# A change to a kernel

A Trainium2 kernel in raw Bass. Each change is traced through the code before it is run; then its result is given, and at the end why.

## The inputs

The reference program's inputs, by name, type and shape:

~~~text
x: float32 [2, 2048, 512]
ctx_1024: float32 [2, 128, 512]
mask_Bx1x1xS2_ik0: int32 [2, 1, 1, 128]
L0_xattn_W_out: float32 [512, 512]
L0_ffn_proj_w: float32 [6, 512]
L0_ffn_anchors: float32 [6, 6]
L0_ffn_routing_temp: float32 []
L0_ffn_w1: float32 [6, 512, 256]
L0_ffn_w2: float32 [6, 256, 512]
~~~

## The kernel

This version passes the check below. Parts that the changes do not touch are left out, as marked.

~~~python
from contextlib import ExitStack
import concourse.bass as bass
from concourse import mybir
ALU = mybir.AluOpType
ACT = mybir.ActivationFunctionType
AX = mybir.AxisListType
F32 = mybir.dt.float32
F32R = mybir.dt.float32r
U32 = mybir.dt.uint32
I32 = mybir.dt.int32
P = 128
HEADS, HD = 16, 32
EXPERTS, HID = 6, 256
LN_EPS = 1e-5
QUANT_TEMP = 0.3
MASKED = 1e20
def xattn_moe(nc, x, ctx_in, mask, w_out, proj_w, anchors, routing_temp, w1, w2, out):
    batches, seq, emb = x.shape
    keys = ctx_in.shape[1]
    kchunks = emb // P
    hpg = P // HD
    blk = 4 * P
    nblk = batches * seq // blk
    ntile = nblk * 4
    blk_per_batch = seq // blk
    scale = float(emb) ** -0.5
# ... lines 27 to 56 left out
    with ctx:
        ctx.enter_context(nc.allow_non_contiguous_dma(reason="one mask value to a partition"))
        base = -(-nc.sbuf_base // 64) * 64
        cursor = [base]
        def size_of(shape):
            n = 4
            for s in shape[1:]:
                n *= s
            return -(-n // 64) * 64
# ... lines 66 to 69 left out
        ident = sb("ident", [P, P])
# ... lines 71 to 75 left out
        earlier = sb("earlier", [P, P])
# ... lines 77 to 98 left out
        xin = sb("xin", [P, 4, emb])
        qT2 = sb("qT2", [P, kchunks, blk])
        xn = sb("xn", [P, 2, emb])
        w2L_base = cursor[0]
        kfT = sb("kfT", [P, batches, kchunks, P])
# ... lines 104 to 106 left out
        selT = sb("selT", [P, batches, kchunks, P], F32R)
# ... lines 108 to 119 left out
        qT, prob = [qT0, qT1, qT2], [prob0, prob1]
        less = sb("less", [P, blk])
        nmax = sb("nmax", [P, 2, 4, HEADS])
        st1 = sb("st1", [P, 4, 6])
        mv1 = sb("mv1", [P, 4, 2])
        vare1 = sb("vare1", [P, 4, 1])
        rstd1 = sb("rstd1", [P, 4, 1])
        mrs1 = sb("mrs1", [P, 4, 1])
        nmr1 = sb("nmr1", [P, 4, 1])
        att_end = cursor[0]
        atL = sb("atL", [P, 2, kchunks, blk], F32R)
        x2_base = cursor[0]
# ... lines 132 to 137 left out
        woH = sb("woH", [P, kchunks, emb], F32R)
        woL = sb("woL", [P, kchunks, emb], F32R)
# ... lines 140 to 166 left out
        spare = cursor[0]
        maski = sb("maski", [P, batches, 1], I32)
        m01 = sb("m01", [P, batches, 1])
        bias = sb("bias", [P, batches, 1])
# ... lines 171 to 173 left out
        un01 = sb("un01", [P, batches, 1])
        pickk = sb("pickk", [P, batches, 1])
        pjraw = sb("pjraw", [EXPERTS, emb])
        cursor[0] = att_end
        kmask = sb("kmask", [P, batches, emb])
# ... lines 179 to 184 stand in the diff
        w1L = sb("w1L", [P, EXPERTS, kchunks, HID], F32R)
        w2L = sb("w2L", [P, EXPERTS, halves, emb], F32R)
        w1H = sb("w1H", [P, EXPERTS, kchunks, HID], F32R)
        w2H = sb("w2H", [P, EXPERTS, halves, emb], F32R)
        cursor[0] = spare
# ... lines 190 to 210 left out
        assert cursor[0] <= nc.sbuf_usable_end
        cursor[0] = att_end
# ... lines 213 to 217 left out
        assert cursor[0] <= x2_base
        cursor[0] = x2_base
        x2t = sb("x2t", [P, RX, emb])
        assert cursor[0] <= mid_base
        cursor[0] = mid_base
        xg = sb("xg", [P, 4, emb])
        ysb = sb("ysb", [P, 2, emb])
        assert cursor[0] <= turned_base
        cursor[0] = turned_base
        yg = sb("yg", [P, RY, 2, emb])
        assert cursor[0] <= exp_end
# ... lines 229 to 235 stand in the diff
        B_LIST = 5
        def out_bank(n, t):
            return I_OUT if n < INSIDE else B_OUT + t
        def t2_bank(n):
# ... lines 240 to 243 left out
        B_X, B_UP, B_H, B_Y = 0, 2, 4, 6
        def sem(name):
            return ctx.enter_context(nc.semaphore(name))
        def sems(name, n):
            return [sem(f"{name}{k}") for k in range(n)]
        s_key, s_load = sem("s_key"), sem("s_load")
        s_ident, s_const, s_row1 = sem("s_ident"), sem("s_const"), sem("s_row1")
        s_set, s_gap = sem("s_set"), sem("s_gap")
        s_kmask, s_cnt, s_pickb, s_pickd, s_kfill, s_selk = (
            sem("s_kmask"), sem("s_cnt"), sem("s_pickb"), sem("s_pickd"), sem("s_kfill"), sem("s_selk"))
        s_ktr, s_kT, s_kftr, s_kfT, s_seltr, s_selT = (
            sem("s_ktr"), sem("s_kT"), sem("s_kftr"), sem("s_kfT"), sem("s_seltr"), sem("s_selT"))
        s_woT, s_woH, s_woL = sem("s_woT"), sem("s_woH"), sem("s_woL")
        s_pjT, s_pj = sem("s_pjT"), sem("s_pj")
        s_pool, s_dve = sem("s_pool"), sem("s_dve")
        x_in = sems("x_in", 4)
# ... lines 260 to 266 stand in the diff
        pv_done, sums_ready, den_done, rec_done, newton_done, less_done, raw_done, at_done = (
            sem("pv_done"), sem("sums_ready"), sem("den_done"), sem("rec_done"), sem("newton_done"), sem("less_done"),
            sem("raw_done"), sem("at_done"))
        xr_in, atH_done, atL_done = sems("xr_in", 4), sem("atH_done"), sem("atL_done")
        out_ready, add_done = sem("out_ready"), sem("add_done")
        st2_done, mv2_done, rs2_done, xn2_done = sem("st2_done"), sem("mv2_done"), sem("rs2_done"), sem("xn2_done")
        nmr2_done, zp_ready, zp_done = sem("nmr2_done"), sem("zp_ready"), sem("zp_done")
        t2_ready, t2_done = sem("t2_ready"), sem("t2_done")
        x2_out = sems("x2_out", 2)
        th = sem("th")
        z_ready, q_done, rt, qa_done, ldif_done, lexp_done, wsel_done, slot_done, w_done = (
            sem("z_ready"), sem("q_done"), sem("rt"), sem("qa_done"), sem("ldif_done"), sem("lexp_done"), sem("wsel_done"),
            sem("slot_done"), sem("w_done"))
        sel_done, pl, pl_ready, used_done, place_done, share_done, scattered = (
            sem("sel_done"), sem("pl"), sem("pl_ready"), sem("used_done"), sem("place_done"), sem("share_done"),
            [sems(f"scattered{p}_", 4) for p in range(2)])
        s_zero, pad_zero, s_pos, tb, pad_ready, tab_done = sem("s_zero"), sem("pad_zero"), sem("s_pos"), sem("tb"), sem("pad_ready"), sem("tab_done")
        wr_in, wH_done, wL_done = sems("wr_in", 2 * EXPERTS), sem("wH_done"), sem("wL_done")
        xg_in = sems("xg_in", 4)
        xt_ready, xh_done, xl_done = sem("xt_ready"), sem("xh_done"), sem("xl_done")
        up_ready, gel_done, ht_ready, hh_done, hl_done = (
            sem("up_ready"), sem("gel_done"), sem("ht_ready"), sem("hh_done"), sem("hl_done"))
        y_ready, yc_done, ya_done, y_out = sem("y_ready"), sem("yc_done"), sem("ya_done"), sems("y_out", 2)
        lst_done, lst_turned, yrow_done = sem("lst_done"), sem("lst_turned"), sem("yrow_done")
        yg_in, x2t_in, o_out = sems("yg_in", RY), sems("x2t_in", RD), sems("o_out", RD)
        half_done, cmb_done = sem("half_done"), sem("cmb_done")
        block = ctx.enter_context(nc.Block())
        def after(eng, semaphore, count):
            if not isinstance(count, int) or count > 0:
                eng.wait_ge(semaphore, count)
        def apart(eng, tick):
            eng.sem_inc(tick, 1)
        def live(v, n):
            return not isinstance(v, int) or 0 <= v < n
        L_LOAD, L_STAT, L_XN, L_XT, L_TOK, L_MT, L_KEY, L_PV, L_DIV = -3, -1, 0, 1, 5, 9, 10, 11, 12
        L_SPLIT, L_MID = L_DIV + 1, L_DIV + 5
        L_ROWS, L_T2 = L_MID - 2, 1
        S_LAST = L_MID + 4 * INSIDE - 1
        def token_bank(h):
            return B_MX + h
        def rows_twice(s):
            return rows_turned(s)[1] == 2
        def unit(v):
            return v // kchunks, v % kchunks
        def batch_of(n):
            return n // blk_per_batch
        def attention_loop(body):
            for s in range(L_LOAD, S_LAST + 1):
                body(s)
        def quarter(s):
            return (s - L_MID) // 4, (s - L_MID) % 4
        def rows_turned(s):
            w = s - L_MID - 4 - L_T2
            return w, 1 if s < S_LAST else 2
        S_END = L_KEY + ntile
# ... lines 322 to 345 left out
        assert TABLE + 4 < TPI * (T1 // TPI) and L_DN + ONE_Y > TABLE + 4
# ... lines 347 to 356 left out
            s = TILES_OF[0] + 9 + c
            return s if s < SLOTS and TILES_OF[c // 4] < tiles else None
# ... lines 359 to 365 stand in the diff
            for b in range(batches):
                sp.dma_start(maski[:, b, :], mask[b, 0, :, :].rearrange("a k -> k a")).then_inc(s_key, 16)
            def setup():
                sp.dma_start(woraw[:], w_out.rearrange("(c p) d -> p c d", p=P)).then_inc(s_load, 16)
                sp.dma_start(pjraw[:], proj_w).then_inc(s_load, 16)
                sp.dma_start(anc[:], anchors.partition_broadcast(P)).then_inc(s_load, 16)
                sp.dma_start(temp[:], routing_temp.partition_broadcast(P)).then_inc(s_load, 16)
# ... lines 373 to 394 left out
            def attention(s):
                if s == L_KEY + 4 * (nblk - 2):
                    sp.wait_ge(xn_done, ntile)
                    sp.wait_ge(xt1_ready, ntile)
                    sp.wait_ge(sc_ready, hpg * 4 * (nblk - 2))
                    for e in range(EXPERTS):
                        load_w1(e)
                if s == L_KEY + 4 * (nblk - 1):
                    sp.wait_ge(mx_ready, ntile)
                    sp.wait_ge(sc_ready, hpg * 4 * (nblk - 1))
                    sp.wait_ge(mt_ready, nblk)
                    for e in range(4):
                        load_w2(e)
                if s == S_END:
                    sp.wait_ge(sc_ready, hpg * ntile)
                    for e in range(4, EXPERTS):
                        load_w2(e)
                w = s - L_LOAD
                if live(w, ntile):
                    n, t = w // 4, w % 4
                    after(sp, xn_done, w - 3)
                    sp.dma_start(xin[:, t, :], x_t[n, t, :, :]).then_inc(x_in[t], 16)
                if s == 0:
                    setup()
                if s == L_ROWS:
                    sp.wait_ge(at_done, 1)
                w = s - L_ROWS
                if live(w, ntile):
                    load_row(w // 4, w % 4)
                w = s - L_MID
                if live(w, ntile):
                    store_rows(w // 4, w % 4)
                if s == S_LAST:
                    for w in range(S_LAST + 1 - L_ROWS, ntile):
                        load_row(w // 4, w % 4)
# ... lines 430 to 494 left out
        def _(pool):
            nc.gpsimd.memset(ident[:], 0.0).then_inc(s_ident, 1)
            pool.wait_ge(s_ident, 1)
            nc.gpsimd.affine_select(out=ident[:], in_=ident[:], compare_op=ALU.not_equal, fill=1.0, base=0,
# ... lines 499 to 505 left out
            nc.gpsimd.memset(selk[:], 0.0).then_inc(s_row1, 1)
            nc.gpsimd.memset(nmhl[:], 0.0).then_inc(s_row1, 1)
            pool.wait_ge(s_row1, 2)
            for g in range(kchunks):
                rows_g = selk[:, :, g, :].rearrange("p b (h r) -> p b h r", h=hpg)[:, :, :, 2 * g:2 * g + 2]
                nc.gpsimd.memset(rows_g, 1.0).then_inc(s_row1, 1)
            ones_at = nmhl[:].rearrange("p n t (h r) -> p (n t h) r", h=hpg)[:, :, R_BIAS:R_BIAS + 2]
            nc.gpsimd.memset(ones_at, 1.0).then_inc(s_row1, 1)
# ... lines 514 to 520 stand in the diff
                    pool.wait_ge(s_gap, 3)
                    for c in range(kchunks):
# ... lines 523 to 535 stand in the diff
                    nc.gpsimd.iota(rank01[:], pattern=[[1, 2]], base=0, channel_multiplier=0,
                                   allow_small_or_imprecise_dtypes=True).then_inc(s_pos, 1)
                    nc.gpsimd.iota(used[:, 0, :], pattern=[[region, EXPERTS]], base=0, channel_multiplier=0,
                                   allow_small_or_imprecise_dtypes=True).then_inc(s_pos, 1)
                    nc.gpsimd.memset(nextexp[:], 1.0).then_inc(s_pos, 1)
                    pool.wait_ge(s_pos, 8)
                    wraps = nextexp[:].rearrange("p (c e) -> p c e", e=EXPERTS)[:, :, 0:1]
                    nc.gpsimd.memset(wraps, 1.0 - EXPERTS).then_inc(s_pos, 1)
                    pool.wait_ge(s_pos, 9)
                    nc.gpsimd.memset(nextexp[:, 0:1], 0.0).then_inc(s_pos, 1)
            def row_factors(n):
                if live(n, nblk):
# ... lines 548 to 550 left out
                    nc.gpsimd.tensor_scalar(vare2[:], mv2[:, :, 1:2], LN_EPS, None, ALU.add).then_inc(rs2_done, 1)
# ... lines 552 to 565 left out
            def attention(s):
# ... lines 567 to 648 left out
        def _(act):
            nc.scalar.preload_act_table_set("natural_log_exp_and_others")
            for b in range(batches):
# ... lines 652 to 670 stand in the diff
                    nc.scalar.activation(projT[:, :, 0:EXPERTS],
                                         ps[:, B_WT, 0:kchunks * EXPERTS].rearrange("p (k e) -> p k e", k=kchunks),
                                         ACT.Copy).then_inc(s_pj, 1)
            def normalise(n, t):
                if live(n, nblk):
                    act.wait_ge(nmr2_done, n + 1)
                    act.wait_ge(x2_out[n % 2], 64 * (n // 2 + 1))
                    nc.scalar.activation(x2[:, n % 4, t, :], x2[:, n % 4, t, :], ACT.Identity, bias=nmr2[:, t, :],
                                         scale=rstd2[:, t, :]).then_inc(xn2_done, 1)
            def rows_out(n, t):
                if live(n, nblk):
                    act.wait_ge(t2_ready, 4 * n + t + 1)
                    after(act, zp_ready, n)
                    nc.scalar.activation(x2T[:, t, :, :],
                                         ps[:, t2_bank(n), :].rearrange("p (k t) -> p k t", k=kchunks), ACT.Copy)\
                      .then_inc(t2_done, 1)
            def upper(z, e):
                wH, wL = (w1H, w1L) if z == 0 else (w2H, w2L)
                act.wait_ge(wr_in[EXPERTS * z + e], 16)
                act.wait_ge(sc_ready, hpg * ntile)
# ... lines 691 to 696 left out
                nc.scalar.activation(wH[:, e, :, :], wL[:, e, :, :].bitcast(F32), ACT.Copy).then_inc(wH_done, 1)
            def logits_part(n):
                if live(n, nblk):
                    act.wait_ge(zp_ready, n + 1)
                    after(act, z_ready, n)
                    nc.scalar.activation(zpart[:], ps[:, z_bank(n), :], ACT.Copy).then_inc(zp_done, 1)
            def squash(n):
                if live(n, nblk):
                    act.wait_ge(z_ready, n + 1)
                    after(act, qa_done, n)
                    nc.scalar.activation(qr[:], ps[:, z_bank(n), 0:4 * 6].rearrange("p (t d) -> p t d", t=4), ACT.Exp if n + 2 < INSIDE else ACT.Tanh,
                                         scale=(2.0 if n + 2 < INSIDE else 1.0) / QUANT_TEMP).then_inc(q_done, 1)
            def exponentials(n):
                if live(n, nblk):
# ... lines 711 to 716 stand in the diff
                if live(u, ntile):
                    n, g = unit(u)
                    act.wait_ge(at_done, u + 1)
                    after(act, out_ready, 4 * (n - 1))
                    nc.scalar.activation(atH[:, n % 2, g, :], atT[:, u % 2, :], ACT.Copy).then_inc(atH_done, 1)
                v = s - L_KEY
                if live(v, ntile):
                    for h in range(hpg):
# ... lines 725 to 730 stand in the diff
                    act.wait_ge(xt1_ready, w + 1)
# ... lines 732 to 737 stand in the diff
                        rows_out(w // 4, w % 4)
                if (s - L_MT) % kchunks == 0 and live((s - L_MT) // kchunks, nblk):
                    n = (s - L_MT) // kchunks
                    act.wait_ge(mt_ready, n + 1)
                    after(act, sc_ready, hpg * kchunks * (n - 1))
                    nc.scalar.activation(mT[:, n % 2, :], ps[:, B_MT, :], ACT.Copy).then_inc(mt_done, 1)
                d = s - L_PV
                if live(d, ntile):
# ... lines 746 to 749 left out
                    nc.scalar.activation(rden[:, d % 2, :], rden[:, d % 2, :], ACT.Exp, scale=-1.0).then_inc(rec_done, 1)
# ... lines 751 to 754 left out
                if q == 2:
                    squash(i - 2)
# ... lines 757 to 770 stand in the diff
                if q == 1:
                    logits_part(i - 2)
                if q == 3:
# ... lines 774 to 780 stand in the diff
            for e in UPPER_LAST:
                upper(*e)
            def experts(i):
                for k in range(TPI):
# ... lines 785 to 793 left out
                    if live(w, tiles):
                        act.wait_ge(xt_ready, w + 1)
                        after(act, up_ready, w - 1)
                        nc.scalar.activation(xgH[:, p, :, :], ps[:, B_X + p, :].rearrange("p (k t) -> p k t", k=kchunks),
                                             ACT.Copy).then_inc(xh_done, 1)
# ... lines 799 to 804 left out
                    if live(w, tiles):
                        act.wait_ge(ht_ready, w + 1)
                        after(act, y_ready, w - 1)
                        nc.scalar.activation(hH[:, p, :, :], ps[:, B_H + p, 0:HID].rearrange("p (j t) -> p j t", j=halves),
                                             ACT.Copy).then_inc(hh_done, 1)
                    w, p, n = tl(i, k, L_DN)
                    if live(w, tiles) and w >= BY_ACT:
                        act.wait_ge(y_ready, w + 1)
                        after(act, y_out[p], 16 * n)
                        nc.scalar.activation(ysb[:, p, :], ps[:, y_bank(w, p), :], ACT.Copy).then_inc(ya_done, 1)
# ... lines 815 to 819 left out
        def _(dve):
            dve.wait_ge(s_key, 16 * (1 + batches))
            chain = [0]
            def link(ins):
# ... lines 824 to 829 stand in the diff
            link(nc.vector.tensor_scalar(bias[:], m01[:], -1.0, MASKED, ALU.add, ALU.mult))
            link(nc.vector.tensor_scalar(un01[:], m01[:], -1.0, 1.0, ALU.mult, ALU.add))
            dve.wait_ge(s_cnt, 1)
            link(nc.vector.scalar_tensor_tensor(pickk[:], ps[:, B_CNT, 0:batches].unsqueeze(2), 0.0, m01[:],
                                                ALU.is_equal, ALU.mult))
            link(nc.vector.scalar_tensor_tensor(eff[:], ps[:, B_CNT, batches:2 * batches].unsqueeze(2), 0.0, bias[:],
# ... lines 836 to 841 stand in the diff
            for b in range(batches):
                rows_b = selk[:, b, :, :].rearrange("p g (h r) -> p (g h) r", h=hpg)
                nc.vector.tensor_copy(rows_b[:, :, R_BIAS:R_BIAS + 1], bhi[:, b, :].unsqueeze(1).to_broadcast([P, HEADS, 1]))\
# ... lines 845 to 873 stand in the diff
                                            axis=AX.X, op=ALU.max, negate=True).then_inc(mx_done, 1)
            RT = 7
            def tanh(n):
                def link(ins, k):
                    ins.then_inc(th, 1)
                    dve.wait_ge(th, 3 * n + k)
                link(nc.vector.tensor_scalar(qr[:], qr[:], 1.0, None, ALU.add), 1)
                link(nc.vector.reciprocal(qr[:], qr[:]), 2)
                link(nc.vector.tensor_scalar(qr[:], qr[:], -2.0, 1.0, ALU.mult, ALU.add), 3)
# ... lines 883 to 885 left out
            def router_logits(n):
# ... lines 887 to 899 left out
                nc.vector.tensor_tensor(ldif[:], lgs[:], lmax[:].unsqueeze(2).to_broadcast([P, 4, EXPERTS]),
                                        ALU.subtract).then_inc(ldif_done, 1)
# ... lines 902 to 928 left out
            def shares_rows(n):
# ... lines 930 to 937 left out
                nc.vector.tensor_reduce(place[:, 4 * n:4 * n + 4, :], pslot[:].rearrange("p k t e -> p t k e"),
                                        axis=AX.X, op=ALU.add).then_inc(slot_done, 1)
# ... lines 940 to 942 left out
            def shares_gates(n):
# ... lines 944 to 952 left out
                nc.vector.tensor_reduce(share[:, 4 * n:4 * n + 4, :], pwgt[:].rearrange("p k t e -> p t k e"),
                                        axis=AX.X, op=ALU.add).then_inc(share_done, 1)
# ... lines 955 to 1030 left out
            def rows_to_tiles():
# ... lines 1032 to 1041 left out
                tabled(nc.vector.tensor_tensor(change[:, 1:n], flat[:, 1:n], flat[:, 0:n - 1], ALU.subtract))
            def rows_of_tokens(n):
                if live(n, nblk):
# ... lines 1045 to 1049 left out
                    tabled(nc.vector.tensor_reduce(moved[:], within[:], axis=AX.X, op=ALU.add))
                    nc.vector.tensor_tensor(y_row[:, 4 * n:4 * n + 4, :].rearrange("p t k -> p (t k)"), mine, moved[:], ALU.add)                      .then_inc(yrow_done, 1)
# ... lines 1052 to 1054 left out
                nc.vector.tensor_copy(tab_col[0:1, L_DN + at:L_DN + at + n], ps[0:1, bank, P:P + n]).then_inc(tab_done, 1)
            def lower(z, e):
                wH, wL = (w1H, w1L) if z == 0 else (w2H, w2L)
# ... lines 1058 to 1079 stand in the diff
                    choices(i - 2)
                if live(v, ntile):
                    maxima(v, TOKEN_ORDER)
                if q == 0 and live(i - 3, nblk):
                    shares_rows(i - 3)
                if q == 1 and live(i - 3, nblk):
# ... lines 1086 to 1091 stand in the diff
                    after(dve, less_done, d - 1)
                    nc.vector.tensor_tensor(newton[:, d % 2, :], ps[:, B_DEN, :], rden[:, d % 2, :], ALU.mult)\
                      .then_inc(newton_done, 1)
# ... lines 1095 to 1106 left out
                if s == S_LAST:
                    shares(i - 2)
                if (i, q) == (blk_per_batch + 2, 3):
# ... lines 1110 to 1116 stand in the diff
                if t == 3:
                    moments(INSIDE)
                for e in LOWER_LAST[t]:
                    lower(*e)
            def put_together(c):
# ... lines 1122 to 1124 left out
                nc.vector.scalar_tensor_tensor(x, yg[:, c % RY, 0, :], share[:, c, 0:1], x, ALU.mult, ALU.add).then_inc(half_done, 1)
                dve.wait_ge(half_done, c + 1)
                nc.vector.scalar_tensor_tensor(x, yg[:, c % RY, 1, :], share[:, c, 1:2], x, ALU.mult, ALU.add).then_inc(cmb_done, 1)
            def experts(i):
                for k in range(TPI):
# ... lines 1130 to 1133 left out
                    if live(w, tiles):
                        dve.wait_ge(xh_done, w + 1)
                        nc.vector.tensor_tensor(xgL[:, p, :, :], ps[:, B_X + p, :].rearrange("p (k t) -> p k t", k=kchunks),
                                                xgH[:, p, :, :], ALU.subtract).then_inc(xl_done, 1)
                    w, p, n = tl(i, k, L_HT)
                    if live(w, tiles):
                        dve.wait_ge(hh_done, w + 1)
                        nc.vector.tensor_tensor(hL[:, p, :, :], ps[:, B_H + p, 0:HID].rearrange("p (j t) -> p j t", j=halves),
                                                hH[:, p, :, :], ALU.subtract).then_inc(hl_done, 1)
# ... lines 1143 to 1172 left out
        def _(pe):
            mm = nc.tensor.matmul
# ... lines 1175 to 1177 left out
            mm(ps[:, B_CNT, 0:batches], earlier[:], m01[:].rearrange("p b z -> p (b z)"), start=True, stop=True)
            mm(ps[:, B_CNT, batches:2 * batches], allones[:], m01[:].rearrange("p b z -> p (b z)"), start=True, stop=True)\
                .then_inc(s_cnt, 1)
            for b in range(batches):
                pe.wait_ge(s_kmask, b + 1)
                for g in range(kchunks):
                    last = nc.tensor.transpose(ps[:, B_KT + b, g * P:(g + 1) * P], kmask[:, b, g * P:(g + 1) * P], ident[:])
                last.then_inc(s_ktr, 1)
# ... lines 1186 to 1197 stand in the diff
                    for g in range(kchunks):
# ... lines 1199 to 1241 stand in the diff
                b = batch_of(n)
                after(pe, exp_done, hpg * v)
                i, q = quarter(v + L_KEY - 1)
                if q == 1 and live(i - 2, nblk):
                    pe.wait_ge(zp_done, i - 1)
                if q == 2 and live(i - 2, nblk):
# ... lines 1248 to 1253 stand in the diff
                pe.wait_ge(mt_done, n + 1)
                for h in range(hpg):
                    r = h * HD
                    mm(ps[:, B_SC + h, :], kT[r:r + HD, b, g, :], qT[n % 3][r:r + HD, g, :], start=True, stop=False)
                for h in range(hpg):
                    r = h * HD
                    mm(ps[:, B_SC + h, :], selT[r:r + R_BIAS + 2, b, g, :], mT[r:r + R_BIAS + 2, n % 2, :], start=False, stop=True)\
                        .then_inc(sc_ready, 1)
            def project(n, t):
                if live(n, nblk):
# ... lines 1264 to 1268 left out
                    elif t == 0:
                        pe.wait_ge(exp_done, hpg * ntile)
                        pe.wait_ge(qT_done, ntile)
# ... lines 1272 to 1276 left out
                    for g in range(kchunks):
                        mm(o, h[:, g, :], woH[:, g, :], start=(g == 0), stop=False)
                        mm(o, h[:, g, :], woL[:, g, :], start=False, stop=False)
                        last = mm(o, l[:, g, :], woH[:, g, :], start=False, stop=(g == kchunks - 1))
                    last.then_inc(out_ready, 1)
            def rows_transposed(n, t):
                if live(n, nblk):
# ... lines 1284 to 1289 left out
                    for c in range(kchunks):
                        last = nc.tensor.transpose(ps[:, t2_bank(n), c * P:(c + 1) * P], x2[:, n % 4, t, c * P:(c + 1) * P],
                                                   ident[:])
                    last.then_inc(t2_ready, 1)
            def logits_part(n):
                if live(n, nblk):
# ... lines 1296 to 1300 left out
                    for c in range(kchunks):
                        last = mm(ps[c * HD:(c + 1) * HD, z_bank(n), :], projT[:, c, :], x2T[:, :, c, :], start=True, stop=True)
                    last.then_inc(zp_ready, 1)
            def logits(n):
                if live(n, nblk):
                    pe.wait_ge(zp_done, n + 1)
                    after(pe, used_done, n)
                    for t in range(4):
                        last = mm(ps[:, z_bank(n), t * EXPERTS:(t + 1) * EXPERTS], zpart[:, t * P:(t + 1) * P], fold[:],
                                  start=True, stop=True)
                    last.then_inc(z_ready, 1)
            def prefix(n):
                if live(n, nblk):
# ... lines 1314 to 1319 left out
                    for t in range(4):
                        last = mm(ps[:, b, PL0 + (t + 1) * EXPERTS:PL0 + 5 * EXPERTS].rearrange("p (t e) -> p t e", e=EXPERTS),
                                  allones[:].bitcast(F32R), sel[:, t:t + 1, :].bitcast(F32R).to_broadcast([P, 4 - t, EXPERTS]), start=False, stop=(t == 3))
                    last.then_inc(pl_ready, 1)
            def turn_list(bank, count):
                pe.wait_ge(lst_done, count)
                for z in range(2):
                    last = nc.tensor.transpose(ps[0:1, bank, z * P:(z + 1) * P], lst[:, z:z + 1], ident[:])
                last.then_inc(lst_turned, 1)
            def attention(s):
                k = s - L_KEY
                def unit_left(heads):
                    if live(k, ntile):
                        pe.wait_ge(exp_done, hpg * k + heads)
                if live(k, ntile):
                    scores_by_key(k)
                a = s - L_TOK
                if live(a, ntile):
                    scores_by_token(a)
                w = s - L_XT
                if live(w, ntile):
                    pe.wait_ge(xn_done, w + 1)
                    after(pe, qT_done, w)
                    unit_left(B_XT + 1)
# ... lines 1344 to 1349 stand in the diff
                    unit_left(I_T2 + 1)
                    rows_transposed(w // 4, w % 4)
                if (s - L_MT) % kchunks == 0 and live((s - L_MT) // kchunks, nblk):
                    n = (s - L_MT) // kchunks
                    pe.wait_ge(nml_done, n + 1)
                    unit_left(B_MT + 1)
                    for t in range(4):
                        last = nc.tensor.transpose(ps[:, B_MT, t * P:(t + 1) * P], nmhl[:, n % 2, t, :], ident[:])
                    last.then_inc(mt_ready, 1)
                v = s - L_PV
                if live(v, ntile):
                    pe.wait_ge(exp_done, hpg * (v + 1))
                    if live(a, ntile):
                        pe.wait_ge(mx_done, hpg * a + TOKEN_ORDER.index(B_DEN - B_MX) + 1)
                    after(pe, newton_done, v)
                    for h in range(hpg):
                        last = mm(ps[h * HD:(h + 1) * HD, B_DEN, :], ones[:], prob[v % 2][:, h, :], start=True, stop=True)
                    last.then_inc(sums_ready, 1)
# ... lines 1368 to 1375 left out
                if i >= 0:
                    unit_left(I_OUT + 1)
# ... lines 1378 to 1381 left out
                if live(v, ntile):
                    b, g = batch_of(unit(v)[0]), unit(v)[1]
                    if live(a, ntile):
                        pe.wait_ge(mx_done, hpg * a + TOKEN_ORDER.index(B_NUM - B_MX) + 1)
                    after(pe, raw_done, v)
                    for h in range(hpg):
                        c = g * P + h * HD
                        last = mm(ps[h * HD:(h + 1) * HD, B_NUM, :], ctok[:, b, c:c + HD], prob[v % 2][:, h, :],
                                  start=True, stop=True)
                    last.then_inc(pv_done, 1)
# ... lines 1392 to 1398 stand in the diff
            pe.wait_ge(mx_done, hpg * ntile)
            pe.wait_ge(tab_done, 2)
# ... lines 1401 to 1404 left out
            def experts(i):
# ... lines 1406 to 1409 left out
                for k in range(TPI):
# ... lines 1411 to 1419 left out
                    if live(w, tiles):
# ... lines 1421 to 1423 left out
                        for c in range(kchunks):
                            last = nc.tensor.transpose(ps[:, B_X + p, c * P:(c + 1) * P], xg[:, r, c * P:(c + 1) * P], ident[:])
                        last.then_inc(xt_ready, 1)
# ... lines 1427 to 1430 left out
                    if live(w, tiles):
# ... lines 1432 to 1435 left out
                        for c in range(kchunks):
# ... lines 1437 to 1439 left out
                            last = mm(o, xgH[:, p, c, :], w1l[:, cols], start=False, stop=(c == kchunks - 1))
                        last.then_inc(up_ready, 1)
                    w, p, n = tl(i, k, L_HT)
                    if live(w, tiles):
                        pe.wait_ge(gel_done, w + 1)
                        after(pe, hl_done, w - 1)
                        for c in range(halves):
                            last = nc.tensor.transpose(ps[:, B_H + p, c * P:(c + 1) * P], gel[:, p, c * P:(c + 1) * P], ident[:])
                        last.then_inc(ht_ready, 1)
                    w, p, n = tl(i, k, L_DN)
                    if live(w, tiles):
# ... lines 1451 to 1459 left out
                        for c in range(halves):
# ... lines 1461 to 1463 left out
                            last = mm(o, hH[:, p, c, :], w2l[:, cols], start=False, stop=(c == halves - 1))
# ... lines 1465 to 1489 left out
~~~

## The check

Each version is built for the chip and then run in the instruction-level simulator with its race detector on. The run must end, and the outputs must be finite and agree with the reference within bounds. A version can fail by a data race, a semaphore race, a deadlock, NaN or inf, wrong values, a read of memory that it has not written, or a refusal by the build. The simulator fills memory that was never written with NaN and refuses most reads of bytes that still belong to an earlier tile.

## Change 1, to the kernel above

~~~diff
--- before.py
+++ after.py
@@ -179,6 +179,8 @@
         kfill = sb("kfill", [P, batches, emb])
         pickb = sb("pickb", [P, batches, P])
         selk = sb("selk", [P, batches, kchunks, P])
+        assert cursor[0] <= x2_base + size_of([P, 4, emb])
+        cursor[0] = x2_base + 3 * size_of([P, 4, emb])
         woraw = sb("woraw", [P, kchunks, emb])
         assert cursor[0] <= mid_base
         cursor[0] = w1L_base
@@ -229,7 +231,7 @@
         ps = ctx.enter_context(nc.psum_tensor("ps", [P, 8, 512], F32))
         B_SC, B_XT, B_MT, B_MX, B_NUM, B_DEN = 0, 0, 3, 4, 6, 7
         TOKEN_ORDER = (3, 2, 0, 1)
-        B_CNT, B_SEL, B_WT, B_FILL, B_KT = 2, 2, 2, 4, 6
+        B_CNT, B_SEL, B_WT, B_FILL, B_KT = 2, 2, 1, 4, 6
         B_OUT = 0
         INSIDE, I_OUT, I_T2, I_Z = nblk - 1, 2, 1, 3
         B_LATE = 7
@@ -260,7 +262,7 @@
         st_done, mv_done = sem("st_done"), sem("mv_done")
         rstd_done, xn_done = sem("rstd_done"), sem("xn_done")
         xt1_ready, qT_done = sem("xt1_ready"), sem("qT_done")
-        mx_ready, mx_done = sem("mx_ready"), sem("mx_done")
+        mx_half, mx_ready, mx_done = sem("mx_half"), sem("mx_ready"), sem("mx_done")
         nmh_done, nml_done = sem("nmh_done"), sem("nml_done")
         mt_ready, mt_done = sem("mt_ready"), sem("mt_done")
         sc_ready, exp_done = sem("sc_ready"), sem("exp_done")
@@ -359,7 +361,8 @@
         def puts(s):
             return [c for c in range(ntok) if put_slot(c) == s]
         N_SETUP_LOADS = 4
-        WT0 = 2
+        WT0 = L_KEY
+        SOON = L_KEY - L_TOK
         @block.sync
         def _(sp):
             sp.dma_start(ctok[:], ctx_in.rearrange("b k d -> k b d")).then_inc(s_key, 16)
@@ -514,7 +517,7 @@
             pool.wait_ge(s_const, 1)
             pool.wait_ge(s_row1, 3 + kchunks)
             def setup(s):
-                if s == 1:
+                if s == 4:
                     nc.gpsimd.memset(ones[:], 1.0).then_inc(s_gap, 1)
                     nc.gpsimd.memset(projT[:], 0.0).then_inc(s_gap, 1)
                     nc.gpsimd.memset(fold[:], 0.0).then_inc(s_gap, 1)
@@ -523,13 +526,13 @@
                         nc.gpsimd.affine_select(out=fold[:], in_=fold[:], compare_op=ALU.not_equal, fill=1.0, base=-HD * c,
                                                 pattern=[[-1, EXPERTS]], channel_multiplier=1).then_inc(s_gap, 1)
                         pool.wait_ge(s_gap, 4 + c)
-                if s == 2:
+                if s == 5:
                     nc.gpsimd.memset(tri[:], 0.0).then_inc(s_const, 1)
                     pool.wait_ge(s_const, 2)
                     nc.gpsimd.affine_select(out=tri[:], in_=tri[:], compare_op=ALU.is_ge, fill=1.0, base=0,
                                             pattern=[[-1, EXPERTS], [1, EXPERTS]], channel_multiplier=0).then_inc(s_const, 1)
                     nc.gpsimd.memset(zeros[:], 0.0).then_inc(s_zero, 1)
-                if s == 3:
+                if s == 6:
                     nc.gpsimd.memset(sel[:, 4, :], 0.0).then_inc(s_pos, 1)
                     nc.gpsimd.iota(slotno[:], pattern=[[0, 1]], base=0, channel_multiplier=1,
                                    allow_small_or_imprecise_dtypes=True).then_inc(s_pos, 1)
@@ -652,19 +655,21 @@
                 act.wait_ge(s_ktr, b + 1)
                 nc.scalar.activation(kT[:, b, :, :], ps[:, B_KT + b, :].rearrange("p (g k) -> p g k", g=kchunks), ACT.Copy)\
                   .then_inc(s_kT, 1)
-            for b in range(batches):
-                act.wait_ge(s_kftr, b + 1)
-                nc.scalar.activation(kfT[:, b, :, :], ps[:, B_FILL + b, :].rearrange("p (g k) -> p g k", g=kchunks), ACT.Copy)\
-                  .then_inc(s_kfT, 1)
-            for b in range(batches):
-                act.wait_ge(s_seltr, b + 1)
-                nc.scalar.activation(selT[:, b, :, :], ps[:, B_SEL + b, :].rearrange("p (g k) -> p g k", g=kchunks), ACT.Copy)\
-                  .then_inc(s_selT, 1)
+            def filled_keys():
+                for b in range(batches):
+                    act.wait_ge(s_kftr, b + 1)
+                    nc.scalar.activation(kfT[:, b, :, :], ps[:, B_FILL + b, :].rearrange("p (g k) -> p g k", g=kchunks), ACT.Copy)\
+                      .then_inc(s_kfT, 1)
+            def selectors():
+                for b in range(batches):
+                    act.wait_ge(s_seltr, b + 1)
+                    nc.scalar.activation(selT[:, b, :, :], ps[:, B_SEL + b, :].rearrange("p (g k) -> p g k", g=kchunks), ACT.Copy)\
+                      .then_inc(s_selT, 1)
             def setup(s):
                 c = s - WT0
                 if 0 <= c < kchunks:
                     act.wait_ge(s_woT, c + 1)
-                    nc.scalar.activation(woH[:, c, :], ps[:, B_WT + c % 2, :], ACT.Copy).then_inc(s_woH, 1)
+                    nc.scalar.activation(woH[:, c, :], ps[:, B_WT, :], ACT.Copy).then_inc(s_woH, 1)
                 if c == kchunks:
                     act.wait_ge(s_pjT, 1)
                     act.wait_ge(s_gap, 3)
@@ -711,6 +716,14 @@
                     act.wait_ge(ldif_done, n + 1)
                     after(act, wsel_done, n)
                     nc.scalar.activation(lexp[:], ldif[:], ACT.Exp).then_inc(lexp_done, 1)
+            def rows_normalised(w):
+                if live(w, ntile):
+                    n, t = w // 4, w % 4
+                    act.wait_ge(rstd_done, 4 * w + 4)
+                    act.wait_ge(x_in[t], 16 * (n + 1))
+                    after(act, xt1_ready, w - 1)
+                    nc.scalar.activation(xn[:, w % 2, :], xin[:, t, :], ACT.Identity, bias=nmr1[:, t, :],
+                                         scale=rstd1[:, t, :]).then_inc(xn_done, 1)
             def attention(s):
                 i, q = quarter(s)
                 u = s - L_SPLIT
@@ -725,6 +738,8 @@
                         act.wait_ge(sc_ready, hpg * v + h + 1)
                         after(act, pv_done, v - 1)
                         nc.scalar.activation(prob[v % 2][:, h, :], ps[:, B_SC + h, :], ACT.Exp, scale=scale).then_inc(exp_done, 1)
+                if 0 < s < 4:
+                    rows_normalised(s - L_XN)
                 w = s - L_XT
                 if live(w, ntile):
                     n, t = w // 4, w % 4
@@ -732,6 +747,7 @@
                     after(act, sc_ready, hpg * kchunks * (n - 2))
                     nc.scalar.activation(qT[n % 3][:, :, t * P:(t + 1) * P],
                                          ps[:, B_XT, :].rearrange("p (k t) -> p k t", k=kchunks), ACT.Copy).then_inc(qT_done, 1)
+                setup(s)
                 if q != 1:
                     w = rows_turned(s)[0]
                     if live(w, ntile):
@@ -757,14 +773,12 @@
                 w = s - L_MID - 4
                 if live(w, ntile):
                     normalise(w // 4, w % 4)
-                w = s - L_XN
-                if live(w, ntile):
-                    n, t = w // 4, w % 4
-                    act.wait_ge(rstd_done, 4 * w + 4)
-                    act.wait_ge(x_in[t], 16 * (n + 1))
-                    after(act, xt1_ready, w - 1)
-                    nc.scalar.activation(xn[:, w % 2, :], xin[:, t, :], ACT.Identity, bias=nmr1[:, t, :],
-                                         scale=rstd1[:, t, :]).then_inc(xn_done, 1)
+                if not 0 < s < 4:
+                    rows_normalised(s - L_XN)
+                if s == 3:
+                    filled_keys()
+                if s == L_TOK:
+                    selectors()
                 if rows_twice(s):
                     w = rows_turned(s)[0] + 1
                     rows_out(w // 4, w % 4)
@@ -774,7 +788,6 @@
                     exponentials(i - 2)
                 for e in UPPER_STEP.get(s, ()):
                     upper(*e)
-                setup(s)
             attention_loop(attention)
             for t in range(4):
                 normalise(INSIDE - 1, t)
@@ -824,6 +837,14 @@
                 chain[0] += 1
                 ins.then_inc(s_set, 1)
                 dve.wait_ge(s_set, chain[0])
+            def statistics(w):
+                n, t = w // 4, w % 4
+                dve.wait_ge(x_in[t], 16 * (n + 1))
+                after(dve, mv_done, w - 3)
+                nc.vector.bn_stats(st1[:, t, :], xin[:, t, :]).then_inc(st_done, 1)
+                dve.wait_ge(st_done, w + 1)
+                after(dve, rstd_done, 4 * (w - 3))
+                nc.vector.bn_aggr(mv1[:, t, :], st1[:, t, :]).then_inc(mv_done, 1)
             link(nc.vector.tensor_scalar(m01[:], maski[:], 0.0, None, ALU.not_equal))
             for b in range(batches):
                 nc.vector.tensor_scalar(kmask[:, b, :], ctok[:, b, :], m01[:, b, :], None, ALU.mult).then_inc(s_kmask, 1)
@@ -836,6 +857,8 @@
                                                 ALU.is_gt, ALU.mult))
             for b in range(batches):
                 nc.vector.tensor_scalar(pickb[:, b, :], allones[:], pickk[:, b, :], None, ALU.mult).then_inc(s_pickb, 1)
+            statistics(0)
+            statistics(1)
             link(nc.vector.tensor_copy(bhi[:].bitcast(F32R), eff[:]))
             link(nc.vector.tensor_tensor(blo[:].bitcast(F32R), eff[:], bhi[:], ALU.subtract))
             dve.wait_ge(s_row1, 2 + kchunks)
@@ -845,29 +868,36 @@
                   .then_inc(s_selk, 1)
                 nc.vector.tensor_copy(rows_b[:, :, R_BIAS + 1:R_BIAS + 2], blo[:, b, :].unsqueeze(1).to_broadcast([P, HEADS, 1]))\
                   .then_inc(s_selk, 1)
-            def fill_keys():
-                for b in range(batches):
-                    dve.wait_ge(s_pickd, b + 1)
-                    nc.vector.scalar_tensor_tensor(kfill[:, b, :], ps[:, B_FILL + b, :], un01[:, b, :], kmask[:, b, :],
-                                                   ALU.mult, ALU.add).then_inc(s_kfill, 1)
+            statistics(2)
+            for b in range(batches):
+                dve.wait_ge(s_pickd, b + 1)
+                nc.vector.scalar_tensor_tensor(kfill[:, b, :], ps[:, B_FILL + b, :], un01[:, b, :], kmask[:, b, :],
+                                               ALU.mult, ALU.add).then_inc(s_kfill, 1)
+            statistics(3)
             def setup(s):
-                if s == 0:
-                    fill_keys()
                 if s == WT0 + 2:
                     dve.wait_ge(s_load, 16 * N_SETUP_LOADS)
                     link(nc.vector.tensor_scalar(tclip[:], temp[:], 0.1, None, ALU.max))
                     link(nc.vector.reciprocal(tinv[:], tclip[:]))
-                c = s - WT0 - 1
+                c = s - WT0
                 if 0 <= c < kchunks:
                     dve.wait_ge(s_woH, c + 1)
-                    nc.vector.tensor_tensor(woL[:, c, :], ps[:, B_WT + c % 2, :], woH[:, c, :], ALU.subtract).then_inc(s_woL, 1)
+                    nc.vector.tensor_tensor(woL[:, c, :], ps[:, B_WT, :], woH[:, c, :], ALU.subtract).then_inc(s_woL, 1)
                 if c == kchunks:
                     dve.wait_ge(s_const, 3)
                     link(nc.vector.tensor_scalar(thr[:], tri[:], -1e-37, None, ALU.mult))
             def maxima(v, heads):
                 n, g = unit(v)
+                after(dve, nml_done, n - 1)
+                if v < SOON:
+                    for k in range(2):
+                        dve.wait_ge(mx_ready if k else mx_half, v + 1)
+                        nc.vector.tensor_reduce(nmax[:, n % 2, 2 * k:2 * k + 2, g * hpg:(g + 1) * hpg].rearrange("p t h -> p h t"),
+                                                ps[:, B_MX:B_MX + hpg, 2 * k * P:2 * (k + 1) * P]
+                                                .rearrange("p h (t k) -> p h t k", t=2),
+                                                axis=AX.X, op=ALU.max, negate=True).then_inc(mx_done, hpg // 2)
+                    return
                 dve.wait_ge(mx_ready, v + 1)
-                after(dve, nml_done, n - 1)
                 for h in heads:
                     nc.vector.tensor_reduce(nmax[:, n % 2, :, g * hpg + h],
                                             ps[:, token_bank(h), :].rearrange("p (t k) -> p t k", t=4),
@@ -1058,22 +1088,18 @@
                 dve.wait_ge(wH_done, EXPERTS * z + e + 1)
                 nc.vector.tensor_tensor(wL[:, e, :, :], wL[:, e, :, :].bitcast(F32), wH[:, e, :, :], ALU.subtract)\
                   .then_inc(wL_done, 1)
-            def attention(s):
-                d = s - L_DIV
+            def raw_product(d):
                 if live(d, ntile):
                     dve.wait_ge(rec_done, d + 1)
                     dve.wait_ge(pv_done, d + 1)
                     after(dve, at_done, d - 1)
                     nc.vector.tensor_tensor(raw[:, d % 2, :], ps[:, B_NUM, :], rden[:, d % 2, :], ALU.mult).then_inc(raw_done, 1)
+            def attention(s):
+                if s >= L_MID + 1:
+                    raw_product(s - L_DIV)
                 w = s - L_STAT
-                if live(w, ntile):
-                    n, t = w // 4, w % 4
-                    dve.wait_ge(x_in[t], 16 * (n + 1))
-                    after(dve, mv_done, w - 3)
-                    nc.vector.bn_stats(st1[:, t, :], xin[:, t, :]).then_inc(st_done, 1)
-                    dve.wait_ge(st_done, w + 1)
-                    after(dve, rstd_done, 4 * (w - 3))
-                    nc.vector.bn_aggr(mv1[:, t, :], st1[:, t, :]).then_inc(mv_done, 1)
+                if live(w, ntile) and w >= 4:
+                    statistics(w)
                 v = s - L_TOK
                 i, q = quarter(s)
                 if q == 3 and live(i - 2, nblk) and i < INSIDE - 1:
@@ -1086,6 +1112,9 @@
                     shares_gates(i - 3)
                 if (i, q) == (blk_per_batch + 2, 0):
                     first_list()
+                setup(s)
+                if s <= L_MID - 1:
+                    raw_product(s - L_PV)
                 d = s - L_PV
                 if live(d, ntile):
                     dve.wait_ge(rec_done, d + 1)
@@ -1110,7 +1139,6 @@
                     keep_list(B_LIST, 0, T1)
                 for e in LOWER_STEP.get(s, ()):
                     lower(*e)
-                setup(s)
             attention_loop(attention)
             for t in range(4):
                 residual(INSIDE, t)
@@ -1186,12 +1214,13 @@
             for b in range(batches):
                 pe.wait_ge(s_pickb, b + 1)
                 mm(ps[:, B_FILL + b, :], pickb[:, b, :], kmask[:, b, :], start=True, stop=True).then_inc(s_pickd, 1)
-            for b in range(batches):
-                pe.wait_ge(s_selk, 2 * (b + 1))
-                pe.wait_ge(s_row1, 2 + kchunks)
-                for g in range(kchunks):
-                    last = nc.tensor.transpose(ps[:, B_SEL + b, g * P:(g + 1) * P], selk[:, b, g, :], ident[:])
-                last.then_inc(s_seltr, 1)
+            def selectors():
+                for b in range(batches):
+                    pe.wait_ge(s_selk, 2 * (b + 1))
+                    pe.wait_ge(s_row1, 2 + kchunks)
+                    for g in range(kchunks):
+                        last = nc.tensor.transpose(ps[:, B_SEL + b, g * P:(g + 1) * P], selk[:, b, g, :], ident[:])
+                    last.then_inc(s_seltr, 1)
             def fill_keys():
                 for b in range(batches):
                     pe.wait_ge(s_kfill, b + 1)
@@ -1199,43 +1228,41 @@
                         last = nc.tensor.transpose(ps[:, B_FILL + b, g * P:(g + 1) * P], kfill[:, b, g * P:(g + 1) * P], ident[:])
                     last.then_inc(s_kftr, 1)
             def setup(s):
-                if s == 0:
-                    fill_keys()
                 c = s - WT0
                 if 0 <= c < kchunks:
                     if c == 0:
                         pe.wait_ge(s_load, 16 * N_SETUP_LOADS)
-                        pe.wait_ge(s_selT, batches)
-                    after(pe, s_woL, c - 1)
+                        pe.wait_ge(s_gap, 1)
                     for r in range(kchunks):
-                        last = nc.tensor.transpose(ps[:, B_WT + c % 2, r * P:(r + 1) * P], woraw[:, r, c * P:(c + 1) * P], ident[:])
+                        last = nc.tensor.transpose(ps[:, B_WT, r * P:(r + 1) * P], woraw[:, r, c * P:(c + 1) * P], ident[:])
                     last.then_inc(s_woT, 1)
                 if c == kchunks:
-                    pe.wait_ge(s_woL, 3)
                     for r in range(kchunks):
                         last = nc.tensor.transpose(ps[:, B_WT, r * EXPERTS:(r + 1) * EXPERTS], pjraw[:, r * P:(r + 1) * P],
                                                    ident[0:EXPERTS, 0:EXPERTS])
                     last.then_inc(s_pjT, 1)
                 if c == kchunks + 1:
-                    pe.wait_ge(s_woL, kchunks)
-                    pe.wait_ge(s_pj, 1)
                     pe.wait_ge(s_const, 3)
                     pe.wait_ge(s_pos, 10)
                     pe.wait_ge(s_gap, 3 + kchunks)
-                    pe.wait_ge(s_kT, batches)
             def scores_by_token(v):
                 n, g = unit(v)
                 pe.wait_ge(qT_done, 4 * n + 4)
                 pe.wait_ge(s_kfT, batches)
                 pe.wait_ge(s_kT, batches)
-                after(pe, mx_done, hpg * v)
+                if v >= SOON:
+                    after(pe, mx_done, hpg * v)
                 after(pe, newton_done, v + L_TOK - L_PV)
                 after(pe, raw_done, v + L_TOK - L_PV)
                 for t in range(4):
+                    if v < SOON and t % 2 == 0:
+                        after(pe, mx_done, hpg * v - (hpg // 2 if t == 0 else 0))
                     for h in range(hpg):
                         r = h * HD
                         last = mm(ps[:, token_bank(h), t * P:(t + 1) * P], qT[n % 3][r:r + HD, g, t * P:(t + 1) * P],
                                   kfT[r:r + HD, batch_of(n), g, :], start=True, stop=True)
+                    if v < SOON and t == 1:
+                        last.then_inc(mx_half, 1)
                 last.then_inc(mx_ready, 1)
             def scores_by_key(v):
                 n, g = unit(v)
@@ -1248,6 +1275,11 @@
                     pe.wait_ge(q_done, i - 1)
                 if q == 3 and live(i - 2, nblk):
                     pe.wait_ge(used_done, i - 1)
+                after(pe, s_woL, min(v + L_KEY - WT0, kchunks))
+                if v + L_KEY > WT0 + kchunks:
+                    pe.wait_ge(s_pj, 1)
+                if v == 0:
+                    pe.wait_ge(s_selT, batches)
                 after(pe, t2_done, rows_turned(v + L_KEY)[0])
                 after(pe, add_done, v + L_KEY - L_MID)
                 pe.wait_ge(qT_done, min(v + L_KEY - L_XT, ntile))
@@ -1344,6 +1376,13 @@
                     for c in range(kchunks):
                         last = nc.tensor.transpose(ps[:, B_XT, c * P:(c + 1) * P], xn[:, w % 2, c * P:(c + 1) * P], ident[:])
                     last.then_inc(xt1_ready, 1)
+                if 0 <= s - WT0 <= kchunks + 1:
+                    unit_left(B_WT + 1)
+                    setup(s)
+                if s == 3:
+                    fill_keys()
+                if s == L_TOK:
+                    selectors()
                 i, q = quarter(s)
                 w = rows_turned(s)[0]
                 if live(w, ntile):
@@ -1392,7 +1431,6 @@
                 if s == S_LAST - 1:
                     pe.wait_ge(mx_done, hpg * ntile)
                     turn_list(B_LIST, 1)
-                setup(s)
             attention_loop(attention)
             for t in range(4):
                 project(INSIDE, t)
~~~

### Trace

1. Hunks in order.
- `woraw` moves to `x2_base + 3 * size_of([P, 4, emb])`; one new assert.
- `B_WT` 2 → 1; new semaphore `mx_half`; `WT0 = L_KEY` = 10; `SOON = L_KEY - L_TOK` = 5.
- Pool setup moves from steps 1, 2, 3 to 4, 5, 6 (`s_gap`, `s_const`, `s_pos`).
- ScalarE: `kfT` copies at s = 3, `selT` copies at s = 5; `woH` reads bank 1; `rows_normalised` comes earlier for s = 1..3; `setup(s)` follows the `qT` copy.
- VectorE: `statistics(0..3)` and the `kfill` writes move to the prologue; `woL` reads bank 1; `maxima` for v < 5 works in two halves over banks 4 to 7; `raw_product` runs early for s ≤ 16; `setup(s)` moves up.
- TensorE: `fill_keys` at s = 3, `selectors` at s = 5, `setup` behind `unit_left(2)`; several waits removed; split waits in `scores_by_token`; new waits in `scores_by_key`.

2. Constants. A bank row of 512 is viewed as `g=kchunks` blocks of 128, so kchunks = 4 and hpg = 4. `L_MID` = 17. `B_FILL + b` and `B_KT + b` = 6 + b give at most two batches; two are assumed. `token_bank(h)` = 4 + h.

3. `raw_product` coverage. s ≤ 16 gives d = s − 11 = 0..5. s ≥ 18 gives d = s − 12 = 6 onward. Each d runs once, in order. At s = 11 it waits `pv_done >= 1`. TensorE reaches that matmul after `mx_done >= 4*6 + 2`, and `maxima(6)` stands earlier in the VectorE step, so no cycle forms among the printed lines.

4. Bank 1 for the weight transposes. At s = 10, `unit_left(2)` waits `exp_done >= 2`, the Exp that reads `B_SC + 1`. ScalarE copies after `s_woT >= 1`, VectorE subtracts after `s_woH >= 1`. At s = 11, `scores_by_key(1)` waits `s_woL >= 1` before it writes bank 1. At s = 14 it waits `s_woL >= 4`, then the `pjraw` transposes follow `exp_done >= 18`. At s = 15, `pe.wait_ge(s_pj, 1)` guards the bank. The removed `s_woL` and `s_pj` waits are replaced by these.

5. Banks 4, 5 at s = 3. `fill_keys` waits `s_kfill >= b + 1`, the increment of the VectorE read of that bank. `scores_by_token` waits `s_kfT >= batches` and `s_kT >= batches` before it writes banks 4 to 7. Both hand-overs hold. ScalarE at s = 3 has issued `rows_normalised(3)` before `filled_keys`, and TensorE at s = 4 needs only that `xn_done`, so the order does not lock.

6. Banks 2, 3 for `selectors` at s = 5. The earlier reader of bank 2 (`B_CNT`) writes `eff` through `link`, which precedes the `s_selk` increments that TensorE waits for. The next writer of bank 3 is the `B_MT` transpose at s = 9. It waits `nml_done >= 1`; `unit_left` is not live at k = −1. At s = 6 TensorE waits `qT_done >= 5` (ScalarE, s = 5, before `selectors`); at s = 7 it waits `qT_done >= 6`, a copy issued after the `selT` copies on ScalarE, whose queue is FIFO. Whether the detector counts that later increment as covering the earlier read is not stated; the printed order supports it. `s_selT` at v = 0 closes bank 2.

7. The split in `scores_by_token`, v = 0 at s = 5. Does a second engine touch a bank while TensorE writes it? The matmuls write `ps[:, token_bank(h), t * P:(t + 1) * P]`, all 128 partitions, banks 4 to 7 for every t. After t = 1 the last matmul increments `mx_half` to 1. At t = 2 the wait is `after(pe, mx_done, hpg * v - 0)` = count 0, which `after` drops. TensorE therefore goes on at once with t = 2, 3, columns 256 to 511 of banks 4 to 7.
VectorE, k = 0, waits `mx_half >= 1` and reads `ps[:, B_MX:B_MX + hpg, 0:256]`, the same four banks on all quadrants. Nothing holds the t = 2, 3 matmuls until that read ends, and nothing holds the read until they end; `mx_ready` is waited only for k = 1.

8. Later trips. v = 1 at t = 0 waits `mx_done >= 4 − 2 = 2`, met by the k = 0 reduce of v = 0. TensorE then writes columns 0 to 255 while the k = 1 reduce of v = 0 reads columns 256 to 511 of the same banks. At t = 2 it waits `mx_done >= 4`, so k = 0 of v = 1 again runs beside t = 2, 3. v = 4 waits 14 and 16 in the same way. v = 5 waits `mx_done >= 20`, which five trips of 2 + 2 supply, so counts agree and the bytes themselves are ordered: each half is read after its increment and overwritten after its reduce.
Disjoint columns do not help. The Trainium skill, "PSUM — Partial Sum Buffer", states that two different engines on one bank and quadrant at once collide whether or not they touch the same bytes, and that PSUM is to be guarded by bank, not by address. The TensorE write and the VectorE read in steps 7 and 8 are an unordered pair on one bank × quadrant. The earlier code read a bank only after `mx_ready` and rewrote it only after `mx_done >= hpg * v`.

9. Operands of the new reduce. The input is [P, 4, 2, 128] from PSUM, spanning four banks; the Trainium skill, "Advanced Engine Details and Errata", states that trn2 can read several banks in one instruction. The output view is [P, h = 4, t = 2], matching the reduction over k. The increment of 2 on `mx_done` is new; the skill does not give a refusal for it, and it remains a small build risk.

10. Prologue statistics. `statistics(0..3)` wait `x_in[t] >= 16`, loaded at SP steps −3..0; `statistics(3)` has count 0 for both `after` waits. In the loop `w >= 4` begins at s = 3 with `mv_done >= 1` and `rstd_done >= 4`. The Pool lines that produce `rstd_done` are left out.

11. `woraw`. It is read by TensorE until s = 13 and lies in the fourth block above `x2_base`; the declaration of `x2` and its first write to slot 3 are left out. The assert `cursor[0] <= mid_base` cannot be summed from the printed lines. `pe.wait_ge(s_gap, 1)` at s = 10 covers the `ones` memset before its first read at s = 11.

12. Weighing. Steps 3 to 6 close, with one soft point at bank 3. Steps 7 and 8 show an unordered TensorE write and VectorE read of banks 4 to 7, first at v = 0, s = 5, and no semaphore orders the pair on any schedule. The forecast is a PSUM bank conflict reported as a data race. A pass would need the detector to judge by bytes only, where the split is sound; a build refusal is less likely.

Verdict before the run: it fails with a data race (chance of passing: 27 in 100).

### Result

The version failed with a data race.

~~~text
PsumBankConflict: PSUM bank conflict (core 0): DVE READ(ps) and the earlier PE WRITE(ps) both use PSUM bank 4, partitions 0-31, and nothing orders them: the earlier instruction is PE instruction #49 and engine DVE is only synchronized with PE instructions through #44.
Prior Instruction I-6798 :  PE Matmult out=[dt.float32@ps_set+2432:[[4096, 128], [1, 128]]] in=[dt.float32@kfT_77_set:[[1024, 32], [1, 128]], dt.float32@qT0_78_set+384:[[2048, 32], [1, 128]]] start_tensor_calc=True stop_tensor_calc=True tile_size=(32, 128) tile_position=(0, 0) 
Current Instruction I-4746 : DVE TensorReduce out=[dt.float32@nmax_92_set:[[128, 128], [1, 4], [16, 2]]] in=[dt.float32@ps_set+2048:[[4096, 128], [512, 4], [128, 2], [1, 128]]] op=AluOpType.max axis=AxisListType.X negate=True  update:S[mx_done]+=2
~~~

## Trying a fix

Steps 7 and 8 found this fault. PE instruction #49, I-6798, writes `ps_set+2432`, columns 384 onward of bank 4, while DVE's I-4746 reads `ps_set+2048` and is ordered only through PE #44. The two halves must lie in separate banks: heads 0, 1 in banks 4, 5, then heads 2, 3 in banks 6, 7.

~~~diff
--- before.py
+++ after.py
@@ -893,7 +893,7 @@
                     for k in range(2):
                         dve.wait_ge(mx_ready if k else mx_half, v + 1)
-                        nc.vector.tensor_reduce(nmax[:, n % 2, 2 * k:2 * k + 2, g * hpg:(g + 1) * hpg].rearrange("p t h -> p h t"),
-                                                ps[:, B_MX:B_MX + hpg, 2 * k * P:2 * (k + 1) * P]
-                                                .rearrange("p h (t k) -> p h t k", t=2),
+                        nc.vector.tensor_reduce(nmax[:, n % 2, :, g * hpg + 2 * k:g * hpg + 2 * k + 2].rearrange("p t h -> p h t"),
+                                                ps[:, B_MX + 2 * k:B_MX + 2 * k + 2, :]
+                                                .rearrange("p h (t k) -> p h t k", t=4),
                                                 axis=AX.X, op=ALU.max, negate=True).then_inc(mx_done, hpg // 2)
                     return
@@ -1255,12 +1255,13 @@
                 after(pe, newton_done, v + L_TOK - L_PV)
                 after(pe, raw_done, v + L_TOK - L_PV)
-                for t in range(4):
-                    if v < SOON and t % 2 == 0:
-                        after(pe, mx_done, hpg * v - (hpg // 2 if t == 0 else 0))
-                    for h in range(hpg):
-                        r = h * HD
-                        last = mm(ps[:, token_bank(h), t * P:(t + 1) * P], qT[n % 3][r:r + HD, g, t * P:(t + 1) * P],
-                                  kfT[r:r + HD, batch_of(n), g, :], start=True, stop=True)
-                    if v < SOON and t == 1:
+                for heads in ((0, 1), (2, 3)) if v < SOON else (range(hpg),):
+                    if v < SOON:
+                        after(pe, mx_done, hpg * v - (hpg // 2 if heads[0] == 0 else 0))
+                    for t in range(4):
+                        for h in heads:
+                            r = h * HD
+                            last = mm(ps[:, token_bank(h), t * P:(t + 1) * P], qT[n % 3][r:r + HD, g, t * P:(t + 1) * P],
+                                      kfT[r:r + HD, batch_of(n), g, :], start=True, stop=True)
+                    if v < SOON and heads[0] == 0:
                         last.then_inc(mx_half, 1)
                 last.then_inc(mx_ready, 1)
~~~

`mx_half` now closes all writes to banks 4, 5 and `mx_ready` those to 6, 7. Before the next trip, `mx_done` at 4v − 2 frees banks 4, 5 and 4v frees 6, 7, so totals stay at 4 a trip and v = 5 still waits for 20. Each reduce covers [P, 2, 4, 128] and writes [P, 2, 4]. The risk left is a fault hidden behind this one, in the moved setup, bank 3 or the left-out Pool lines; a pass is more likely. Chance of passing: 77 in 100.

The patched version passed the check.

The pass confirms the cause: with the halves divided by bank, the conflict is gone and the rest of the version passes. The patch cures the fault and keeps the early first reduce, which now takes two heads over all four t instead of four heads over two. Nothing was run on a chip. The moved setup and the other hunks were not tested alone, so each is not proven by itself.

## Why change 1 failed

The rule that decides is the one in the Trainium skill, "PSUM — Partial Sum Buffer": two engines on one bank and quadrant must be ordered whatever columns they touch. Before the change, VectorE read only after `mx_ready`, and TensorE rewrote only after `mx_done >= hpg * v`. On a chip the skill reports a collision error and wrong reads when such accesses overlap (not run here).

The trace in hindsight. Steps 7 and 8 decided it and hold. One clause of step 5 is false: at s = 4 TensorE also waits `qT_done >= 3` through `after(pe, qT_done, w)`. That copy stands before `filled_keys` on ScalarE, so the step's conclusion holds.

The results settle step 9's doubt, since the build accepted the increment of 2, and step 12's, since the detector judges by bank and quadrant. Step 8's second pair was not reached in the failing run; in the patched version v = 1 writes banks 4, 5 beside a read of banks 6, 7.

Step 6's order at bank 3 stands unchanged in the patched version, and the detector accepted it; whether a left-out wait helps there is not shown. Steps 3, 6, 10 and 11 rested on left-out lines, and the pass shows no fault in them. Step 2 assumed two batches, and the message bears that out: the `kfT` row of 1024 is 2 × 4 × 128.

To carry over. When a change lets a reader start on part of a PSUM tile before the matmuls finish, list the banks and quadrants that each side touches, not the columns. Accesses by any two of TensorE, VectorE and ScalarE that may overlap in time need different banks or quadrants; on the same bank and quadrant, a wait has to order the pair.
